# A change to a kernel

A Trainium2 kernel in raw Bass. Each change is traced through the code before it is run; then its result is given, and at the end why.

## The inputs

From the reference program:

~~~python
kernel_name = 'mk_cond_seq_d1_seqx_r2_49be34'
~~~

The reference program's inputs, by name, type and shape:

~~~text
x: float32 [2, 2048, 512]
cond_1024: float32 [2, 512]
L0_cond_norm_g: float32 [512]
L0_cond_norm_b: float32 [512]
L0_cond_Wq: float32 [512, 512]
L0_cond_bq: float32 [512]
L0_cond_Wk: float32 [512, 512]
L0_cond_bk: float32 [512]
L0_cond_Wv: float32 [512, 512]
L0_cond_bv: float32 [512]
L0_cond_emb_W: float32 [512, 1024]
L0_cond_emb_b: float32 [1024]
L0_cond_sn_g: float32 [512]
L0_cond_sn_b: float32 [512]
L0_cond_out_W: float32 [512, 512]
L0_cond_out_b: float32 [512]
~~~

## The kernel

This version passes the check below. Parts that the changes do not touch are left out, as marked.

~~~python
import math
from contextlib import ExitStack
import concourse.bass as bass
from concourse import mybir
F32 = mybir.dt.float32
F16 = mybir.dt.float16
I32 = mybir.dt.int32
ALU = mybir.AluOpType
ACT = mybir.ActivationFunctionType
AX = mybir.AxisListType
P = 128
HEADS = 16
EPS = 1e-5
Z_SCALE = 256.0
EK_SHIFT = 15 * math.log(2.0)
TOP = 8192.0
# ... lines 17 to 21 left out
def linear_attention_block(nc, x, cond, norm_g, norm_b, Wq, bq, Wk, bk, Wv, bv, emb_W, emb_b,
                           sn_g, sn_b, out_W, out_b, out):
    B, T, D = x.shape
    C = D // P
# ... lines 26 to 35 stand in the diff
        return w.rearrange("(j p) n -> p j n", p=P)
    def rows(v):
        return v.rearrange("(j p) -> j p", p=P)
    with ExitStack() as ctx:
        def sb(name, shape, dt=F32):
            return ctx.enter_context(nc.sbuf_tensor(name, shape, dt))
        def sem(name):
            return ctx.enter_context(nc.semaphore(name))
        wk = sb("wk", [P, 2, C, D], F16)
        wq = sb("wq", [P, 2, C, D], F16)
        wo = sb("wo", [P, 2, C, D], F16)
        wv = sb("wv", [P, C, D])
        NB = 3 + 4 * B
        wide = sb("wide", [P, NB, D])
        kb_row, qb_row, vb_row = wide[:, 0, :], wide[:, 1, :], wide[:, 2, :]
        def batch_row(kind, b):
            return wide[:, 3 + 4 * b + kind, :]
        MUL, ADD, GOB, GATE = range(4)
        ident = sb("ident", [P, P])
        ident16 = sb("ident16", [P, P], F16)
        ones = sb("ones", [P, P])
        z256 = sb("z256", [P, 1])
        cols = sb("cols", [P, NR])
# ... lines 59 to 74 stand in the diff
        zh = sb("zh", [P, 2 * NP, D], F16)
        zl = sb("zl", [P, 2 * NP, D], F16)
        zT = sb("zT", [P, 2 * NP, 2, C, P], F16)
        k_all = sb("k_all", [P, NP, 2, D])
        x_in = sb("x_in", [P, 4, 2, D])
        z_sb = sb("z_sb", [P, 2, 2, D])
# ... lines 81 to 104 left out
        spot = sb("spot", [P, 2, 1])
# ... lines 106 to 108 left out
        spare = k_all[:, :, :, :].rearrange("p i u c -> p (i u c)")
        PAIR = 2 * D
        t_sb = spare[:, 0:PAIR].rearrange("p (u c) -> p u c", u=2)
# ... lines 112 to 138 stand in the diff
            return isinstance(g, int) and g < n
        def ahead(i, g, u, n):
# ... lines 141 to 143 left out
        def over_tiles(eng, b, peel, step):
# ... lines 145 to 148 left out
            with eng.Fori(peel, NP - 3) as i:
                for u in range(2):
                    step(i, i + first, u)
        def over_pairs(eng, b, peel, end, step):
# ... lines 153 to 155 left out
                step(i, first + i)
            with eng.Fori(peeled, end) as i:
# ... lines 158 to 185 stand in the diff
                    sp.wait_ge(S["z_ready"], 2 * g - 6)
                sp.dma_start(x_in[:, g % 4, :, :], x_v[g]).then_inc(S["x_in_done"], 16)
            def load_residual(g):
                if not starts(g, 1):
                    sp.wait_ge(S["xr_in"], 16 * g)
                sp.dma_start(xr[:, g % 4, :, :], x_v[g]).then_inc(S["xr_in"], 16)
            def store(g):
                if not starts(g, 1):
                    sp.wait_ge(S["stored"], 16 * g)
                sp.wait_ge(S["out_ready"], 2 * g + 2)
                sp.dma_start(out_v[g], fo[:, g % 2, :, :]).then_inc(S["stored"], 16)
            for b in range(B):
                first = b * NP
                for i in range(4, NP):
                    load_x(first + i)
# ... lines 201 to 206 stand in the diff
                def step(i, g):
                    store(g)
                    load_residual(g + 4)
                if b + 1 < B:
                    sp.wait_ge(S["g_pair"], first + NP)
                    load_x(first + NP + 2)
                    load_x(first + NP + 3)
                over_pairs(sp, b, 1, NP - 4, step)
                for i in range(NP - 4, NP):
                    store(first + i)
            sp.wait_ge(S["stored"], 16 * B * NP)
        @block.gpsimd
        def _(pool):
# ... lines 220 to 222 left out
            pool.affine_select(out=ident[:, :], in_=ident[:, :], compare_op=ALU.not_equal, fill=1.0, base=0,
                               pattern=[[-1, P]], channel_multiplier=1).then_inc(S["const_ready"], 1)
            pool.wait_ge(S["const_ready"], 3)
            pool.tensor_copy(ident16[:, :], ident[:, :]).then_inc(S["const_ready"], 1)
            def low_z(g, i):
                pool.wait_ge(S["zh_ready"], g + 1)
                pool.tensor_tensor(zl[:, bass.ts(i, 2), :], z_sb[:, g % 2, :, :], zh[:, bass.ts(i, 2), :],
                                   ALU.subtract).then_inc(S["zl_ready"], 1)
            def sub_max(g, i):
                if not starts(g, 2):
                    pool.wait_ge(S["s_done"], g - 1)
                    pool.wait_ge(S["ekl_ready"], g - 1)
# ... lines 235 to 240 stand in the diff
                m = q_max[:, g % 2, u, :].rearrange("p (h o) -> p h o", o=1)
                pool.tensor_tensor(q, q, m.broadcast_to([P, HEADS, DH]), ALU.subtract).then_inc(S["qsub_done"], 1)
            def modulate(g, u, b):
                pool.wait_ge(S["n_ready"], 2 * g + u + 1)
                y = y_sb[:, g % 2, u, :]
                pool.tensor_tensor(y, y, batch_row(MUL, b), ALU.mult).then_inc(S["mul_ready"], 1)
            def residual(g, u, b):
                pool.wait_ge(S["xr_in"], 16 * g + 16)
                r = xr[:, g % 4, u, :]
                pool.tensor_tensor(r, r, batch_row(GOB, b), ALU.add).then_inc(S["xg_ready"], 1)
# ... lines 251 to 259 left out
            for b in range(B):
# ... lines 261 to 267 left out
                with pool.Fori(2, NP) as i:
                    low_z(i + first, i)
                pool.wait_ge(S["kT_done"], b + 1)
                pool.memset(acc[:, :, :], 0.0).then_inc(S["acc_cleared"], 1)
                pool.wait_ge(S["mrow_ready"], b + 1)
                if b > 0:
                    pool.wait_ge(S["ctx_done"], b)
                if b == 0:
                    pool.wait_ge(S["emb_done"], 1)
                sub_max(first, 0)
                sub_max(first + 1, 1)
# ... lines 279 to 286 stand in the diff
                for u in range(4):
                    sub_q_max(first + u // 2, u % 2)
                if b == 0:
                    pool.wait_ge(S["wide_in"], 16)
# ... lines 291 to 303 left out
                for i in range(NP - 3, NP + 1):
                    step(i, first + i, 0)
# ... lines 306 to 313 stand in the diff
                    act.wait_ge(S["stored"], 16 * g - 16)
                act.activation(fo[:, g % 2, u, :], ps[:, OUT_BANK, :], ACT.Identity,
                               scale=inv_o[:, b:b + 1]).then_inc(S["fin_ready"], 1)
            def normalise_z(g):
                act.wait_ge(S["stat_ready_z"], g + 1)
                if not starts(g, 2):
                    act.wait_ge(S["zl_ready"], g - 1)
                for u in range(2):
                    act.activation(z_sb[:, g % 2, u, :], x_in[:, g % 4, u, :], ACT.Identity,
                                   bias=z_nmr[:, g % 2, u:u + 1],
                                   scale=root[:, g % 2, u:u + 1]).then_inc(S["z_ready"], 1)
# ... lines 325 to 327 left out
            def keep_zT(g, i, u):
                if u == 0:
                    act.wait_ge(S["t_done"], 2 * g + 2)
                act.activation(zT[:, 2 * i + u, :, :, :].rearrange("p s j c -> p (s j c)"), ps16[:, Q_BANK + u, :],
                               ACT.Copy).then_inc(S["zT_ready"], 1)
# ... lines 333 to 350 left out
            def normalise_y(g, u):
                act.wait_ge(S["ystat_ready"], 2 * g + u + 1)
                y = y_sb[:, g % 2, u, :]
                act.activation(y, y, ACT.Identity, bias=y_nmr[:, g % 2, u:u + 1],
                               scale=y_root[:, g % 2, u:u + 1]).then_inc(S["n_ready"], 1)
            def tanh_h(g, u):
                act.wait_ge(S["cols_ready"], 1)
                act.wait_ge(S["h_ready"], 2 * g + u + 1)
                act.activation(t_sb[:, u, :], y_sb[:, g % 2, u, :], ACT.Tanh, scale=0.5).then_inc(S["tanh_ready"], 1)
            def high_s(g, u, b):
                act.wait_ge(S["sT_done"], 2 * g + u + 1)
                if not starts(g, 1):
# ... lines 363 to 380 stand in the diff
                    normalise_z(g + 2)
                    high_z(g + 2, i + 2)
                    for u in range(2):
                        keep_zT(g + 1, i + 1, u)
                over_pairs(act, b, 1, NP - 2, step_a)
# ... lines 386 to 404 stand in the diff
                act.activation(gT[:, 0:2, :], ps[:, G_BANK:G_BANK + 2, :], ACT.Copy).then_inc(S["gT_ready"], 1)
                def step(i, g, u):
# ... lines 407 to 431 left out
        def _(dve):
# ... lines 433 to 473 left out
            def front(g):
                for u in range(2):
                    stats_x(g, u)
                aggregate_x(g)
                halve_x(g)
                guess_x(g)
                for n in range(3):
                    square_x(g, n)
                    root_x(g, n)
                finish_x(g)
# ... lines 484 to 492 left out
                dve.tensor_tensor(acc[:, u, :], acc[:, u, :], k_all[:, i, u, :], ALU.max).then_inc(S["kmax_done"], 1)
            def split_ek(g):
                dve.wait_ge(S["exp_done"], g + 1)
                dve.tensor_tensor(acc[:, :, :], acc[:, :, :], ek[:, g % 2, :, :], ALU.add).then_inc(S["s_done"], 1)
# ... lines 497 to 502 left out
            def keep_q(g, u):
                dve.wait_ge(S["q_done"], 2 * g + u + 1)
                if not starts(g, 2):
                    dve.wait_ge(S["eqT_done"], 2 * g + u - 3)
                dve.scalar_tensor_tensor(out=q_sb[:, g % 2, u, :], in0=ps[:, Q_BANK + u, :], scalar=inv_q[:, 0:1],
                                         in1=qb_row, op0=ALU.mult, op1=ALU.add).then_inc(S["q_evac"], 1)
            def max_q(g, u):
                dve.wait_ge(S["q_evac"], 2 * g + u + 1)
                dve.tensor_reduce(q_max[:, g % 2, u, :], q_sb[:, g % 2, u, :].rearrange("p (h d) -> p h d", d=DH),
                                  AX.X, ALU.max).then_inc(S["qmax_done"], 1)
# ... lines 513 to 557 left out
                dve.tensor_tensor(y, y, batch_row(ADD, b), ALU.add).then_inc(S["h_ready"], 1)
# ... lines 559 to 563 left out
            def low_s(g, u, b):
                dve.wait_ge(S["sh_ready"], 2 * g + u + 1)
                dve.scalar_tensor_tensor(out=sT[:, 1, u, :, :].rearrange("p j c -> p (j c)"), in0=ps[:, ST_BANK, :],
                                         scalar=top_r[:, 3 + b:4 + b],
                                         in1=sT[:, 0, u, :, :].rearrange("p j c -> p (j c)"), op0=ALU.mult,
                                         op1=ALU.subtract).then_inc(S["sl_ready"], 1)
            done = [0]
            def link(ins):
                done[0] += 1
                ins.then_inc(S["setup_step"], 1)
                dve.wait_ge(S["setup_step"], done[0])
# ... lines 575 to 662 stand in the diff
                    dve.wait_ge(S["stored"], 16 * first)
                dve.wait_ge(S["acc_cleared"], 2 * b + 1)
# ... lines 665 to 686 left out
                step_a(NP - 4, first + NP - 4, False)
                for i in range(NP - 3, NP):
# ... lines 689 to 695 stand in the diff
                dve.wait_ge(S["ctx_step"], 6 * b + 1)
                dve.tensor_tensor(m_diag[:, :, :], ident[:, :].rearrange("p (o c) -> p o c", o=1).broadcast_to([P, C, P]),
                                  m_col[:, :].rearrange("p (j o) -> p j o", o=1).broadcast_to([P, C, P]),
# ... lines 699 to 720 stand in the diff
                dve.reciprocal(r_s[:, :], ps[:, CTX_BANK + 1, 0:C]).then_inc(S["ctx_step"], 1)
                dve.wait_ge(S["ctx_step"], 6 * b + 2)
                dve.wait_ge(S["ctx_done"], b + 1)
                for r in range(HC):
                    q = slice(r * DH, (r + 1) * DH)
                    last = dve.tensor_tensor(
                        ctx_bd[q, :, r, 0:DH], ps[q, CTX_BANK, :].rearrange("p (j c) -> p j c", j=C)[:, :, q],
                        r_s[q, :].rearrange("p (j o) -> p j o", o=1).broadcast_to([DH, C, DH]), ALU.mult)
                    last.then_inc(S["ctx_step"], 1)
                dve.wait_ge(S["ctx_step"], 6 * b + 6)
                for r in range(HC):
                    q = slice(r * DH, (r + 1) * DH)
                    last = dve.tensor_tensor(
# ... lines 734 to 788 left out
        def _(pe):
            def three(out_ap, high, low, w, ready=None):
                n = 0
                for s, part in ((0, high), (1, high), (0, low)):
                    for j in range(C):
                        last = pe.matmul(out_ap, part(j), w[:, s, j, :], start=(n == 0), stop=(n == 3 * C - 1))
                        n += 1
                last.then_inc(ready, 1)
            def turn_z(g, i):
                pe.wait_ge(S["zl_ready"], g + 1)
                for u in range(2):
                    for s, z in enumerate((zh, zl)):
                        for j in range(C):
                            last = pe.transpose(ps16[:, Q_BANK + u, (s * C + j) * P:(s * C + j + 1) * P],
                                                z[:, 2 * i + u, j * P:(j + 1) * P], ident16[:, :])
                    last.then_inc(S["t_done"], 1)
            def product_k(g, i, u):
# ... lines 806 to 808 left out
                bank = K_BANK + 2 * (g % 2) + u
                three(ps[:, bank, :], lambda j: zT[:, 2 * i + u, 0, j, :], lambda j: zT[:, 2 * i + u, 1, j, :], wk,
                      S["k_done"])
            def product_q(g, i, u):
                if not starts(g, 1):
                    pe.wait_ge(S["q_evac"], 2 * g + u - 1)
                three(ps[:, Q_BANK + u, :], lambda j: zT[:, 2 * i + u, 0, j, :], lambda j: zT[:, 2 * i + u, 1, j, :],
                      wq, S["q_done"])
            def product_g(g, i, start, stop):
                pe.wait_ge(S["ekl_ready"], g + 1)
                for u in range(2):
                    for c in range(C):
                        for n, (z, e) in enumerate(((zh, ekh), (zh, ekl), (zl, ekh))):
                            last = pe.matmul(ps[:, G_BANK + c, :], z[:, 2 * i + u, c * P:(c + 1) * P],
                                             e[:, g % 2, u, :], start=start and u == 0 and n == 0,
                                             stop=stop and u == 1 and n == 2)
                last.then_inc(S["g_pair"], 1)
                return last
            def turn_q(g, a, u):
# ... lines 828 to 830 left out
                for j in range(C):
                    last = pe.transpose(ps[:, EQT_BANK + u, j * P:(j + 1) * P], q_sb[:, a, u, j * P:(j + 1) * P],
                                        ident[:, :])
                last.then_inc(S["eqT_done"], 1)
            def product_y(g, u):
# ... lines 836 to 838 left out
                for j in range(C):
                    last = pe.matmul(ps[:, Y_BANK + j // 2, (j % 2) * YW:(j % 2 + 1) * YW], eqT[:, u, j, :],
                                     ctx_bd[:, j, :, :].rearrange("p h d -> p (h d)"), start=True, stop=True)
                last.then_inc(S["y_done"], 1)
            def turn_s(g, a, u):
                pe.wait_ge(S["s_ready"], 2 * g + u + 1)
                if not (starts(g, 1) and u == 0):
                    pe.wait_ge(S["sl_ready"], 2 * g + u)
                for j in range(C):
                    last = pe.transpose(ps[:, ST_BANK, j * P:(j + 1) * P], y_sb[:, a, u, j * P:(j + 1) * P],
                                        ident[:, :])
                last.then_inc(S["sT_done"], 1)
            def product_out(g, u):
                pe.wait_ge(S["sl_ready"], 2 * g + u + 1)
# ... lines 853 to 890 stand in the diff
                def step_a(i, g, more=True):
                    product_k(g, i, 0)
                    if more:
                        pe.wait_ge(S["zT_ready"], 2 * g + 2)
                        turn_z(g + 1, i + 1)
# ... lines 896 to 921 stand in the diff
                    for u in range(2):
# ... lines 923 to 935 stand in the diff
                product_y(first, 0)
                turn_q(first + 1, 1, 0)
# ... lines 938 to 944 stand in the diff
                    a3 = (a + (u + 3) // 2) % 2
# ... lines 946 to 948 left out
                    if lives(i5):
                        product_q(g5, i5, u5)
# ... lines 951 to 970 left out
def kernel(**inputs):
# ... lines 972 to 980 left out
    shape = arrays["in_x_dram"].shape
# ... lines 982 to 985 left out
~~~

## The check

Each version is built for the chip and then run in the instruction-level simulator with its race detector on. The run must end, and the outputs must be finite and agree with the reference within bounds. A version can fail by a data race, a semaphore race, a deadlock, NaN or inf, wrong values, a read of memory that it has not written, or a refusal by the build. The simulator fills memory that was never written with NaN and refuses most reads of bytes that still belong to an earlier tile.

## Change 1, to the kernel above

~~~diff
--- before.py
+++ after.py
@@ -26,10 +26,8 @@
     DH = D // HEADS
     HC = P // DH
     NP = T // (2 * P)
-    EC = emb_W.shape[1] // P
     YW = HC * (DH + 1)
-    VR = 8 * C
-    NR = VR + EC + B * C
+    NR = (2 + B) * C
     x_v = x.rearrange("b (i p u) c -> (b i) p u c", p=P, u=2)
     out_v = out.rearrange("b (i p u) c -> (b i) p u c", p=P, u=2)
     def chunked(w):
@@ -59,16 +57,13 @@
         prm = sb("prm", [NR, P])
         silu2 = sb("silu2", [P, B * C])
         silu_t = sb("silu_t", [P, B * C])
-        emb_c = sb("emb_c", [P, EC, B])
-        final_c = sb("final_c", [P, NB, C])
-        final_r = sb("final_r", [NB * C, P])
-        stat = sb("stat", [P, 3 + B])
-        stat_m = sb("stat_m", [3, 1])
-        stat_d = sb("stat_d", [3, 3])
+        size_c = sb("size_c", [P, C])
+        stat = sb("stat", [P, 3])
+        stat_m = sb("stat_m", [1, 1])
+        norm_top = sb("norm_top", [P, 2, C])
         pow2 = sb("pow2", [P, 3 + B])
         top_r = sb("top_r", [P, 3 + B])
-        bound = sb("bound", [P, B, 2])
-        bound_m = sb("bound_m", [B, 1])
+        bound = sb("bound", [B, 2])
         bound_d = sb("bound_d", [B, B])
         inv_k, inv_q = sb("inv_k", [P, 1]), sb("inv_q", [P, 1])
         inv_o = sb("inv_o", [P, B])
@@ -112,27 +107,25 @@
         sT = spare[:, PAIR:2 * PAIR].bitcast(F16).rearrange("p (s u j c) -> p s u j c", s=2, u=2, j=C)
         fo = spare[:, 2 * PAIR:4 * PAIR].rearrange("p (a u c) -> p a u c", a=2, u=2)
         xr = spare[:, 4 * PAIR:8 * PAIR].rearrange("p (a u c) -> p a u c", a=4, u=2)
-        wk_raw, wq_raw, wo_raw = (
-            spare[:, n * C * D:(n + 1) * C * D].rearrange("p (j n) -> p j n", j=C) for n in range(3))
-        zT_words = zT[:, :, :, :, :].rearrange("p t s j c -> p (t s j c)").bitcast(F32)
-        wk_g, wq_g = (zT_words[:, n * C * D:(n + 1) * C * D].rearrange("p (j n) -> p j n", j=C) for n in (2, 3))
+        wk_raw, wo_raw = (spare[:, n * C * D:(n + 1) * C * D].rearrange("p (j n) -> p j n", j=C) for n in range(2))
+        wq_raw = wk_raw
+        SNG, SNB, OUTB, COND, EMBB, EMB = 3, 4, 5, 6, 7, 9
         emb_a = ek[:, :, :, :].rearrange("p a u c -> p (a u) c").rearrange("p (j h) c -> p j (h c)", h=2)
         emb_b2 = q_sb[:, :, :, :].rearrange("p a u c -> p (a u) c").rearrange("p (j h) c -> p j (h c)", h=2)
-        scratch = nc.dram_tensor("rows_scratch", [NB * C, P], F32, kind="Internal").ap()
+        scratch = nc.dram_tensor("rows_scratch", [B, 4 * D], F32, kind="Internal").ap()
         ps = ctx.enter_context(nc.psum_tensor("ps", [P, 8, D], F32))
         ps16 = ps[:, :, :].bitcast(F16)
         Q_BANK, K_BANK, EQT_BANK, Y_BANK, OUT_BANK, ST_BANK = 0, 2, 2, 4, 6, 7
         G_BANK, M_BANK, CTX_BANK = 2, 6, 6
-        names = """prm_in x_in_done wk_in wq_in wv_in wo_in emb_in const_ready prm_T cols_ready silu_ready silu2_ready
-            emb_done fin_done rowsT rows_copied scr_out wide_in stat_ready statT stat_max_done stat_b
-            wk_scaled wq_scaled wk_hi wq_hi wo_hi wk_ready wq_ready wo_ready wv_ready bound_ready boundT
-            bound_diag bound_b scales_ready setup_step fin_step
-            x_stats x_step stat_ready_z z_ready zh_ready zl_ready t_done zT_ready k_done k_ready kmax_done
-            kT_done mdiag_ready mrow_done mrow_ready acc_cleared
+        names = """prm_in bias_in rows_in x_in_done wk_in wq_in wv_in wo_in emb_in const_ready prm_T cols_ready
+            silu_ready silu2_ready emb_done emb_kept scr_out wide_in stat_ready statT stat_max_done
+            stat_b bias_done bias_ready wk_hi w_scaled w_high wk_ready w_ready wv_ready bound_diag bound_b
+            scales_ready setup_step x_stats x_step stat_ready_z z_ready zh_ready zl_ready t_done zT_ready
+            k_done k_ready kmax_done kT_done mdiag_ready mrow_done mrow_ready acc_cleared
             ksub_done exp_done ekh_ready ekl_ready s_done g_pair s_sum gT_ready ctx_done ctx_step ctx_ready
-            q_done q_evac qmax_done qsub_done qexp_done eqT_done eqT_ready y_done y_ready y_stats y_step ystat_ready gated
-            n_ready mul_ready h_ready tanh_ready s_ready sT_done sh_ready sl_ready o_done fin_ready
-            xr_in xg_ready out_ready stored rq_step""".split()
+            q_done q_evac qmax_done qsub_done qexp_done eqT_done eqT_ready y_done y_ready y_stats y_step
+            ystat_ready gated n_ready mul_ready h_ready tanh_ready s_ready sT_done sh_ready sl_ready o_done
+            fin_ready xr_in xg_ready out_ready stored rq_step""".split()
         S = {n: sem(n) for n in names}
         block = ctx.enter_context(nc.Block())
         def starts(g, n):
@@ -158,28 +151,14 @@
                 step(i, i + first)
         @block.sync
         def _(sp):
-            for n, v in enumerate([norm_g, norm_b, bq, bk, bv, sn_g, sn_b, out_b]):
-                sp.dma_start(prm[n * C:(n + 1) * C, :], rows(v)).then_inc(S["prm_in"], 16)
-            sp.dma_start(prm[VR:VR + EC, :], rows(emb_b)).then_inc(S["prm_in"], 16)
-            sp.dma_start(prm[VR + EC:NR, :], cond.rearrange("b (j p) -> (b j) p", p=P)).then_inc(S["prm_in"], 16)
+            sp.dma_start(x_in[:, 0, :, :], x_v[0]).then_inc(S["x_in_done"], 16)
             sp.dma_start(wk_raw, chunked(Wk)).then_inc(S["wk_in"], 16)
-            sp.dma_start(x_in[:, 0, :, :], x_v[0]).then_inc(S["x_in_done"], 16)
-            sp.dma_start(wq_raw, chunked(Wq)).then_inc(S["wq_in"], 16)
-            sp.dma_start(wo_raw, chunked(out_W)).then_inc(S["wo_in"], 16)
-            sp.wait_ge(S["x_in_done"], 16)
-            sp.dma_start(x_in[:, 1, :, :], x_v[1]).then_inc(S["x_in_done"], 16)
-            for n in range(2, 4):
+            for n in range(1, 4):
                 sp.wait_ge(S["x_in_done"], 16 * n)
                 sp.dma_start(x_in[:, n, :, :], x_v[n]).then_inc(S["x_in_done"], 16)
-            sp.dma_start(wv[:, :, :], chunked(Wv)).then_inc(S["wv_in"], 16)
             sp.dma_start(emb_a, chunked(emb_W)[:, 0:2, :]).then_inc(S["emb_in"], 16)
             sp.dma_start(emb_b2, chunked(emb_W)[:, 2:4, :]).then_inc(S["emb_in"], 16)
-            sp.wait_ge(S["rows_copied"], 1)
-            sp.dma_start(scratch, final_r[:, :]).then_inc(S["scr_out"], 16)
-            sp.wait_ge(S["scr_out"], 16)
-            sp.dma_start(wide[:, :, :].rearrange("p n c -> p (n c)"),
-                         scratch.rearrange("(o r) c -> o (r c)", o=1).broadcast_to([P, NB * D])
-                         ).then_inc(S["wide_in"], 16)
+            sp.dma_start(wv[:, :, :], chunked(Wv)).then_inc(S["wv_in"], 16)
             def load_x(g):
                 sp.wait_ge(S["x_in_done"], 16 * g)
                 if not starts(g, 4):
@@ -201,6 +180,17 @@
                 if b + 1 < B:
                     load_x(first + NP)
                     load_x(first + NP + 1)
+                if b == 0:
+                    sp.wait_ge(S["ksub_done"], 2)
+                    sp.dma_start(wq_raw, chunked(Wq)).then_inc(S["wq_in"], 16)
+                    sp.wait_ge(S["ksub_done"], 4)
+                    sp.dma_start(wo_raw, chunked(out_W)).then_inc(S["wo_in"], 16)
+                    sp.wait_ge(S["bound_diag"], 1)
+                    sp.dma_start(scratch.rearrange("b (r n) -> b r n", n=D), wide[0:B, 3:7, :]).then_inc(S["scr_out"], 16)
+                    sp.wait_ge(S["scr_out"], 16)
+                    sp.dma_start(wide[:, 3:NB, :].rearrange("p n c -> p (n c)"),
+                                 scratch.rearrange("b r -> (b r)").rearrange("(o r) -> o r", o=1)
+                                 .broadcast_to([P, 4 * B * D])).then_inc(S["wide_in"], 16)
                 sp.wait_ge(S["ksub_done"], first + NP)
                 for i in range(4):
                     load_residual(first + i)
@@ -235,6 +225,9 @@
                 pool.tensor_tensor(ek[:, g % 2, :, :], k_all[:, i, :, :],
                                    m_row.rearrange("p (o c) -> p o c", o=1).broadcast_to([P, 2, D]),
                                    ALU.subtract).then_inc(S["ksub_done"], 1)
+            def split_low(w, raw, n):
+                pool.wait_ge(S["w_high"], n)
+                pool.tensor_tensor(w[:, 1, :, :], raw, w[:, 0, :, :], ALU.subtract).then_inc(S["w_ready"], 1)
             def sub_q_max(g, u):
                 pool.wait_ge(S["qmax_done"], 2 * g + u + 1)
                 q = q_sb[:, g % 2, u, :].rearrange("p (h d) -> p h d", d=DH)
@@ -279,8 +272,12 @@
                 if b + 1 < B:
                     for i in range(2, NP):
                         sub_max(first + i, i)
-                        if i in (4, 6):
+                        if i in (5, 7):
                             low_z(first + NP + i // 2 - 2, i // 2 - 2)
+                        if i == 6:
+                            split_low(wq, wq_raw, 1)
+                if b == 0:
+                    split_low(wo, wo_raw, 2)
                 else:
                     with pool.Fori(2, NP) as i:
                         sub_max(i + first, i)
@@ -306,8 +303,19 @@
                     step(i, first + i, 1)
         @block.scalar
         def _(act):
+            for n, v in enumerate((norm_g, norm_b)):
+                act.dma_start(prm[n * C:(n + 1) * C, :], rows(v)).then_inc(S["prm_in"], 16)
+            act.dma_start(prm[2 * C:NR, :], cond.rearrange("b (j p) -> (b j) p", p=P)).then_inc(S["prm_in"], 16)
+            for n, v in enumerate((bk, bq, bv)):
+                act.dma_start(wide[0:1, n, :], v.rearrange("(o c) -> o c", o=1)).then_inc(S["bias_in"], 16)
+            for n, v in ((SNG, sn_g), (SNB, sn_b), (OUTB, out_b)):
+                act.dma_start(wide[0:B, n, :], v.rearrange("(o c) -> o c", o=1).broadcast_to([B, D])
+                              ).then_inc(S["rows_in"], 16)
+            act.dma_start(wide[0:B, EMBB:EMBB + 2, :].rearrange("b n c -> b (n c)"),
+                          emb_b.rearrange("(o c) -> o c", o=1).broadcast_to([B, 2 * D])).then_inc(S["rows_in"], 16)
+            act.dma_start(wide[0:B, COND, :], cond).then_inc(S["rows_in"], 16)
             act.wait_ge(S["cols_ready"], 1)
-            act.activation(silu_t[:, :], cols[:, VR + EC:NR], ACT.Tanh, scale=0.5).then_inc(S["silu_ready"], 1)
+            act.activation(silu_t[:, :], cols[:, 2 * C:NR], ACT.Tanh, scale=0.5).then_inc(S["silu_ready"], 1)
             def keep_out(g, u, b):
                 act.wait_ge(S["o_done"], 2 * g + u + 1)
                 if u == 0 and not starts(g, 2):
@@ -363,18 +371,31 @@
                     act.wait_ge(S["o_done"], 2 * g + u - 1)
                 act.activation(sT[:, 0, u, :, :].rearrange("p j c -> p (j c)"), ps[:, ST_BANK, :], ACT.Identity,
                                scale=top_r[:, 3 + b:4 + b]).then_inc(S["sh_ready"], 1)
-            def split_high(w, raw, n, ready):
-                act.activation(w[:, 0, :, :], raw, ACT.Identity, scale=top_r[:, n:n + 1]).then_inc(ready, 1)
+            def keep_row(n, bank):
+                act.wait_ge(S["bias_done"], n + 1)
+                act.activation(wide[:, n, :], ps[:, bank, :], ACT.Copy).then_inc(S["bias_ready"], 1)
+            def scale_split_high(w, raw, n):
+                act.wait_ge(S["scales_ready"], n + 1)
+                if n == 1:
+                    act.wait_ge(S["bias_done"], 3)
+                    for j in range(C):
+                        act.activation(raw[:, j, :], raw[:, j, :], ACT.Identity,
+                                       scale=norm_top[:, 1, j:j + 1]).then_inc(S["w_scaled"], 1)
+                else:
+                    act.activation(raw, raw, ACT.Identity, scale=top_r[:, 2:3]).then_inc(S["w_scaled"], 1)
+                act.wait_ge(S["w_scaled"], C * min(n, 1) + (n - 1))
+                act.activation(w[:, 0, :, :], raw, ACT.Copy).then_inc(S["w_high"], 1)
             normalise_z(0)
             high_z(0, 0)
             act.wait_ge(S["scales_ready"], 1)
-            split_high(wk, wk_g, 0, S["wk_hi"])
-            split_high(wq, wq_g, 1, S["wq_hi"])
-            split_high(wo, wo_raw, 2, S["wo_hi"])
+            for j in range(C):
+                act.activation(wk[:, 0, j, :], wk_raw[:, j, :], ACT.Identity,
+                               scale=norm_top[:, 0, j:j + 1]).then_inc(S["wk_hi"], 1)
+            keep_row(0, 6)
+            keep_zT(0, 0, 0)
+            keep_zT(0, 0, 1)
             normalise_z(1)
             high_z(1, 1)
-            keep_zT(0, 0, 0)
-            keep_zT(0, 0, 1)
             for b in range(B):
                 first = b * NP
                 def step_a(i, g):
@@ -386,19 +407,34 @@
                 for i in range(NP - 1, NP):
                     for u in range(2):
                         keep_zT(first + i, i, u)
+                if b == 0:
+                    act.wait_ge(S["emb_done"], 1)
+                    act.activation(wide[0:B, EMB:EMB + 2, :], ps[0:B, K_BANK:K_BANK + 2, :], ACT.Copy,
+                                   scale=0.5).then_inc(S["emb_kept"], 1)
+                    act.wait_ge(S["bias_done"], 2)
+                    act.activation(wide[:, 2, :], ps[:, K_BANK + 2, :], ACT.Copy).then_inc(S["bias_ready"], 1)
+                    for j in range(C):
+                        act.activation(wv[:, j, :], wv[:, j, :], ACT.Identity,
+                                       scale=cols[:, j:j + 1]).then_inc(S["wv_ready"], 1)
                 exp_k(first)
                 exp_k(first + 1)
                 if b + 1 < B:
                     for i in range(2, NP):
                         exp_k(first + i)
-                        if i in (3, 5):
-                            n = i // 2 - 1
+                        if i == 5:
+                            scale_split_high(wq, wq_raw, 1)
+                        if i in (4, 6):
+                            n = i // 2 - 2
                             normalise_z(first + NP + n)
                             act.wait_ge(S["g_pair"], first + n + 1)
                             high_z(first + NP + n, n)
                 else:
                     with act.Fori(2, NP) as i:
                         exp_k(i + first)
+                if b == 0:
+                    act.wait_ge(S["bias_done"], 3)
+                    act.activation(wide[:, 1, :], ps[:, 6, :], ACT.Copy).then_inc(S["bias_ready"], 1)
+                    scale_split_high(wo, wo_raw, 2)
                 for u in range(4):
                     exp_q(first + u // 2, u % 2)
                 act.wait_ge(S["g_pair"], first + NP)
@@ -575,88 +611,74 @@
             dve.wait_ge(S["prm_T"], 1)
             dve.tensor_copy(cols[:, :], ps[:, 7, 0:NR]).then_inc(S["cols_ready"], 1)
             dve.wait_ge(S["cols_ready"], 1)
-            dve.wait_ge(S["wk_in"], 16)
-            for j in range(C):
-                last = dve.tensor_scalar(wk_g[:, j, :], wk_raw[:, j, :], cols[:, j:j + 1], None, ALU.mult)
-            link(last)
-            dve.tensor_reduce(stat[:, 0:1], wk_g, AX.XY, ALU.max, apply_absolute_value=True)
-            dve.wait_ge(S["wq_in"], 16)
-            for j in range(C):
-                last = dve.tensor_scalar(wq_g[:, j, :], wq_raw[:, j, :], cols[:, j:j + 1], None, ALU.mult)
-            link(last)
-            dve.tensor_reduce(stat[:, 1:2], wq_g, AX.XY, ALU.max, apply_absolute_value=True)
-            dve.wait_ge(S["wo_in"], 16)
-            dve.tensor_reduce(stat[:, 2:3], wo_raw, AX.XY, ALU.max, apply_absolute_value=True).then_inc(S["stat_ready"], 1)
-            def spread_max(n, turned, m, d, ready):
-                link(dve.tensor_reduce(m[:, :], turned, AX.X, ALU.max))
-                dve.tensor_scalar(d[:, :], ident[0:n, 0:n], m[:, 0:1], None, ALU.mult).then_inc(ready, 1)
+            dve.wait_ge(S["silu_ready"], 1)
+            dve.scalar_tensor_tensor(out=silu2[:, :], in0=silu_t[:, :], scalar=1.0, in1=cols[:, 2 * C:NR],
+                                     op0=ALU.add, op1=ALU.mult).then_inc(S["silu2_ready"], 1)
+            front(0)
+            def size_weight(n, raw, came, scaled):
+                dve.wait_ge(came, 16)
+                link(dve.tensor_reduce(size_c[:, :], raw, AX.X, ALU.max, apply_absolute_value=True))
+                if scaled:
+                    link(dve.tensor_tensor(size_c[:, :], size_c[:, :], cols[:, 0:C], ALU.mult))
+                dve.tensor_reduce(stat[:, n:n + 1], size_c[:, :], AX.X, ALU.max,
+                                  apply_absolute_value=True).then_inc(S["stat_ready"], 1)
+            def size_all(n):
+                dve.wait_ge(S["statT"], n + 1)
+                dve.tensor_reduce(stat_m[:, :], ps[0:1, 7, 0:P], AX.X, ALU.max).then_inc(S["stat_max_done"], 1)
             def to_power(src, a, z):
                 link(dve.tensor_scalar(pow2[:, a:z], src, 1e-30, None, ALU.max))
                 link(dve.tensor_scalar(pow2[:, a:z].bitcast(I32), pow2[:, a:z].bitcast(I32), EXPONENT, None,
                                        ALU.bitwise_and))
                 link(dve.reciprocal(top_r[:, a:z], pow2[:, a:z]))
                 link(dve.tensor_scalar(top_r[:, a:z], top_r[:, a:z], TOP, None, ALU.mult))
-            dve.wait_ge(S["statT"], 1)
-            spread_max(3, ps[0:3, 6, 0:P], stat_m, stat_d, S["stat_max_done"])
-            dve.wait_ge(S["stat_b"], 1)
-            to_power(ps[:, 6, 0:3], 0, 3)
-            dve.tensor_scalar(inv_k[:, :], pow2[:, 0:1], 1.0 / (TOP * Z_SCALE), None, ALU.mult)
-            dve.tensor_scalar(inv_q[:, :], pow2[:, 1:2], 1.0 / (TOP * Z_SCALE), None, ALU.mult).then_inc(S["scales_ready"], 1)
-            def split_low(w, raw, n, high, ready):
-                dve.wait_ge(high, 1)
-                dve.scalar_tensor_tensor(out=w[:, 1, :, :], in0=raw, scalar=top_r[:, n:n + 1], in1=w[:, 0, :, :],
-                                         op0=ALU.mult, op1=ALU.subtract).then_inc(ready, 1)
-            front(0)
-            split_low(wk, wk_g, 0, S["wk_hi"], S["wk_ready"])
+            def scale_weight(n, inv):
+                dve.wait_ge(S["stat_b"], n + 1)
+                to_power(ps[:, 7, P:P + 1], n, n + 1)
+                if inv is not None:
+                    link(dve.tensor_scalar(norm_top[:, n, :], cols[:, 0:C], top_r[:, n:n + 1], None, ALU.mult))
+                    link(dve.tensor_scalar(inv[:, :], pow2[:, n:n + 1], 1.0 / (TOP * Z_SCALE), None, ALU.mult))
+                dve.memset(spot[:, 0, 0:1], 0.0).then_inc(S["scales_ready"], 1)
+            size_weight(0, wk_raw, S["wk_in"], True)
+            size_all(0)
+            scale_weight(0, inv_k)
+            for j in range(C):
+                dve.wait_ge(S["wk_hi"], j + 1)
+                last = dve.scalar_tensor_tensor(out=wk[:, 1, j, :], in0=wk_raw[:, j, :],
+                                                scalar=norm_top[:, 0, j:j + 1], in1=wk[:, 0, j, :], op0=ALU.mult,
+                                                op1=ALU.subtract)
+            last.then_inc(S["wk_ready"], 1)
             front(1)
-            split_low(wq, wq_g, 1, S["wq_hi"], S["wq_ready"])
-            split_low(wo, wo_raw, 2, S["wo_hi"], S["wo_ready"])
             front(2)
-            dve.wait_ge(S["silu_ready"], 1)
-            dve.scalar_tensor_tensor(out=silu2[:, :], in0=silu_t[:, :], scalar=1.0, in1=cols[:, VR + EC:NR],
-                                     op0=ALU.add, op1=ALU.mult).then_inc(S["silu2_ready"], 1)
-            dve.wait_ge(S["emb_done"], 1)
-            for j in range(C):
-                last = dve.tensor_scalar(wv[:, j, :], wv[:, j, :], cols[:, j:j + 1], None, ALU.mult)
-            last.then_inc(S["wv_ready"], 1)
-            pc = ps[:, 7, :]
-            link(dve.scalar_tensor_tensor(out=emb_c[:, :, :], in0=pc[:, 0:EC * B].rearrange("p (o b) -> p o b", b=B),
-                                     scalar=0.5, in1=cols[:, VR:VR + EC].rearrange("p (o b) -> p o b", b=1)
-                                     .broadcast_to([P, EC, B]), op0=ALU.mult, op1=ALU.add))
-            for n, r in enumerate((3, 2, 4)):
-                link(dve.tensor_tensor(final_c[:, n, :], pc[:, EC * B + n * C:EC * B + (n + 1) * C],
-                                       cols[:, r * C:(r + 1) * C], ALU.add))
-            sng, snb, ob = cols[:, 5 * C:6 * C], cols[:, 6 * C:7 * C], cols[:, 7 * C:8 * C]
-            for b in range(B):
-                scale, shift = emb_c[:, 0:C, b], emb_c[:, C:2 * C, b]
-                gate = cols[:, VR + EC + b * C:VR + EC + (b + 1) * C]
-                f = 3 + 4 * b
-                link(dve.scalar_tensor_tensor(out=final_c[:, f + MUL, :], in0=scale, scalar=1.0, in1=sng,
-                                              op0=ALU.add, op1=ALU.mult))
-                link(dve.scalar_tensor_tensor(out=final_c[:, f + ADD, :], in0=scale, scalar=1.0, in1=snb,
-                                              op0=ALU.add, op1=ALU.mult))
-                link(dve.tensor_tensor(final_c[:, f + ADD, :], final_c[:, f + ADD, :], shift, ALU.add))
-                link(dve.tensor_tensor(final_c[:, f + GOB, :], gate, ob, ALU.mult))
-                link(dve.tensor_copy(final_c[:, f + GATE, :], gate))
-                link(dve.tensor_reduce(bound[:, b, :], final_c[:, f:f + 2, :], AX.X, ALU.max,
-                                       apply_absolute_value=True))
-                dve.scalar_tensor_tensor(out=stat[:, 3 + b:4 + b], in0=bound[:, b, 0:1], scalar=math.sqrt(D) * 1.01,
-                                         in1=bound[:, b, 1:2], op0=ALU.mult, op1=ALU.add).then_inc(S["bound_ready"], 1)
-            dve.wait_ge(S["rowsT"], 1)
-            dve.tensor_copy(final_r[:, :], ps[0:NB * C, 7, 0:P]).then_inc(S["rows_copied"], 1)
-            dve.wait_ge(S["boundT"], 1)
-            spread_max(B, ps[0:B, 6, 0:P], bound_m, bound_d, S["bound_diag"])
-            dve.wait_ge(S["bound_b"], 1)
-            to_power(ps[:, 6, 0:B], 3, 3 + B)
-            for b in range(B):
-                link(dve.scalar_tensor_tensor(out=inv_o[:, b:b + 1], in0=pow2[:, 3 + b:4 + b], scalar=0.5 / TOP ** 2,
-                                              in1=pow2[:, 2:3], op0=ALU.mult, op1=ALU.mult))
             link(dve.memset(ctx_bd[:, :, :, :], 0.0))
             for r in range(HC):
                 last = dve.memset(ctx_bd[r * DH:(r + 1) * DH, :, r, DH:DH + 1], 1.0)
             link(last)
             link(dve.memset(z256[:, :], Z_SCALE))
-            dve.wait_ge(S["wide_in"], 16)
+            dve.wait_ge(S["bias_ready"], 1)
+            def modulation_rows():
+                rw = lambda n: wide[0:B, n, :]
+                dve.wait_ge(S["rows_in"], 80)
+                dve.wait_ge(S["emb_kept"], 1)
+                link(dve.tensor_tensor(wide[0:B, EMB:EMB + 2, :], wide[0:B, EMB:EMB + 2, :],
+                                       wide[0:B, EMBB:EMBB + 2, :], ALU.add))
+                for n in (SNG, SNB):
+                    link(dve.scalar_tensor_tensor(out=rw(n), in0=rw(EMB), scalar=1.0, in1=rw(n), op0=ALU.add,
+                                                  op1=ALU.mult))
+                link(dve.tensor_tensor(rw(SNB), rw(SNB), rw(EMB + 1), ALU.add))
+                link(dve.tensor_tensor(rw(OUTB), rw(OUTB), rw(COND), ALU.mult))
+                link(dve.tensor_reduce(bound[:, :], wide[0:B, SNG:SNB + 1, :], AX.X, ALU.max,
+                                       apply_absolute_value=True))
+                link(dve.scalar_tensor_tensor(out=bound[:, 0:1], in0=bound[:, 0:1], scalar=math.sqrt(D) * 1.01,
+                                              in1=bound[:, 1:2], op0=ALU.mult, op1=ALU.add))
+                dve.tensor_scalar(bound_d[:, :], ident[0:B, 0:B], bound[:, 0:1], None,
+                                  ALU.mult).then_inc(S["bound_diag"], 1)
+            def scale_silu():
+                dve.wait_ge(S["bound_b"], 1)
+                to_power(ps[:, 7, P:P + B], 3, 3 + B)
+                for b in range(B):
+                    link(dve.scalar_tensor_tensor(out=inv_o[:, b:b + 1], in0=pow2[:, 3 + b:4 + b],
+                                                  scalar=0.5 / TOP ** 2, in1=pow2[:, 2:3], op0=ALU.mult,
+                                                  op1=ALU.mult))
             for b in range(B):
                 first = b * NP
                 if b > 0:
@@ -689,7 +711,6 @@
                     for u in range(2):
                         keep_k(first + i, i, u)
                         running_max(first + i, i, u)
-                keep_q(first, 0)
                 dve.wait_ge(S["kT_done"], b + 1)
                 dve.tensor_reduce(m_col[:, :], ps[:, M_BANK:M_BANK + 2, :].rearrange("p u (j t) -> p j u t", j=C),
                                   AX.XY, ALU.max).then_inc(S["ctx_step"], 1)
@@ -699,22 +720,35 @@
                                   ALU.mult).then_inc(S["mdiag_ready"], 1)
                 dve.wait_ge(S["mrow_done"], b + 1)
                 dve.tensor_scalar(m_row, ps[:, M_BANK, :], EK_SHIFT, None, ALU.subtract).then_inc(S["mrow_ready"], 1)
-                keep_q(first, 1)
-                keep_q(first + 1, 0)
-                keep_q(first + 1, 1)
-                for u in range(4):
-                    max_q(first + u // 2, u % 2)
                 dve.wait_ge(S["acc_cleared"], 2 * b + 2)
                 split_ek(first)
                 split_ek(first + 1)
                 if b + 1 < B:
                     for i in range(2, NP):
                         split_ek(first + i)
-                        if i in (2, 4):
+                        if i in (3, 5):
                             front(first + NP + i // 2 - 1)
+                        if i == 2:
+                            size_weight(1, wq_raw, S["wq_in"], True)
+                        elif i == 3:
+                            size_all(1)
+                        elif i == 4:
+                            scale_weight(1, inv_q)
+                            size_weight(2, wo_raw, S["wo_in"], False)
+                        elif i == 5:
+                            size_all(2)
+                        elif i == 6:
+                            scale_weight(2, None)
+                            modulation_rows()
+                    scale_silu()
                 else:
                     with dve.Fori(2, NP) as i:
                         split_ek(i + first)
+                if b == 0:
+                    dve.wait_ge(S["bias_ready"], 3)
+                for u in range(4):
+                    keep_q(first + u // 2, u % 2)
+                    max_q(first + u // 2, u % 2)
                 dve.wait_ge(S["g_pair"], first + NP)
                 dve.tensor_copy(gT[:, 2:4, :], ps[:, G_BANK + 2:G_BANK + 4, :]).then_inc(S["gT_ready"], 1)
                 dve.wait_ge(S["s_sum"], b + 1)
@@ -853,38 +887,28 @@
                 if not (starts(g, 1) and u == 0):
                     pe.wait_ge(S["fin_ready"], 2 * g + u)
                 three(ps[:, OUT_BANK, :], lambda j: sT[:, 0, u, j, :], lambda j: sT[:, 1, u, j, :], wo, S["o_done"])
+            def turn_size(n):
+                pe.wait_ge(S["stat_ready"], n + 1)
+                pe.transpose(ps[0:1, 7, 0:P], stat[:, n:n + 1], ident[:, :]).then_inc(S["statT"], 1)
+            def spread_size(n):
+                pe.wait_ge(S["stat_max_done"], n + 1)
+                pe.matmul(ps[:, 7, P:P + 1], ones[0:1, :], stat_m[:, :], start=True, stop=True).then_inc(S["stat_b"], 1)
+            def bias_product(n, w, bank):
+                for j in range(C):
+                    pe.matmul(ps[:, bank, :], cols[:, C + j:C + j + 1].broadcast_to([P, P]), w[:, j, :],
+                              start=(j == 0), stop=False)
+                pe.matmul(ps[:, bank, :], ones[0:1, :], wide[0:1, n, :], start=False,
+                          stop=True).then_inc(S["bias_done"], 1)
             pe.wait_ge(S["const_ready"], 4)
-            pe.wait_ge(S["prm_in"], 160)
+            pe.wait_ge(S["prm_in"], 48)
             pe.transpose(ps[:, 7, 0:NR], prm[:, :], ident[0:NR, 0:NR]).then_inc(S["prm_T"], 1)
-            pe.wait_ge(S["stat_ready"], 1)
-            pe.transpose(ps[0:3, 6, 0:P], stat[:, 0:3], ident[:, :]).then_inc(S["statT"], 1)
-            pe.wait_ge(S["stat_max_done"], 1)
-            pe.matmul(ps[:, 6, 0:3], ones[0:3, :], stat_d[:, :], start=True, stop=True).then_inc(S["stat_b"], 1)
             pe.wait_ge(S["cols_ready"], 1)
-            pe.wait_ge(S["silu2_ready"], 1)
-            pe.wait_ge(S["emb_in"], 32)
-            for o in range(EC):
-                for j in range(C):
-                    e = emb_a if j < 2 else emb_b2
-                    pe.matmul(ps[:, 7, o * B:(o + 1) * B], e[:, j % 2, o * P:(o + 1) * P], silu2[:, j:B * C:C],
-                              start=(j == 0), stop=(j == C - 1))
+            turn_z(0, 0)
             pe.wait_ge(S["wk_in"], 16)
-            pe.wait_ge(S["wq_in"], 16)
-            pe.wait_ge(S["wv_in"], 16)
-            for n, w in enumerate((wk_raw, wq_raw, wv)):
-                for o in range(C):
-                    at = EC * B + n * C + o
-                    for j in range(C):
-                        last = pe.matmul(ps[:, 7, at:at + 1], w[:, j, o * P:(o + 1) * P],
-                                         cols[:, C + j:C + j + 1], start=(j == 0), stop=(j == C - 1))
-            last.then_inc(S["emb_done"], 1)
-            pe.wait_ge(S["bound_ready"], B)
-            pe.transpose(ps[0:NB * C, 7, 0:P], final_c[:, :, :].rearrange("p n j -> p (n j)"),
-                         ident[:, :]).then_inc(S["rowsT"], 1)
-            pe.transpose(ps[0:B, 6, 0:P], stat[:, 3:3 + B], ident[:, :]).then_inc(S["boundT"], 1)
-            pe.wait_ge(S["bound_diag"], 1)
-            pe.matmul(ps[:, 6, 0:B], ones[0:B, :], bound_d[:, :], start=True, stop=True).then_inc(S["bound_b"], 1)
-            turn_z(0, 0)
+            pe.wait_ge(S["bias_in"], 48)
+            turn_size(0)
+            spread_size(0)
+            bias_product(0, wk_raw, 6)
             pe.wait_ge(S["wk_ready"], 1)
             for b in range(B):
                 first = b * NP
@@ -896,26 +920,58 @@
                     product_k(g, i, 1)
                 over_pairs(pe, b, 2, NP - 1, step_a)
                 step_a(NP - 1, first + NP - 1, False)
-                if b == 0:
-                    pe.wait_ge(S["wq_ready"], 1)
                 pe.wait_ge(S["zT_ready"], 2 * (first + NP))
-                product_q(first, 0, 0)
+                if b == 0:
+                    pe.wait_ge(S["silu2_ready"], 1)
+                    pe.wait_ge(S["emb_in"], 32)
+                    pe.wait_ge(S["k_ready"], 2 * NP - 2)
+                    for h in range(2):
+                        for j in range(C):
+                            e = emb_a if j < 2 else emb_b2
+                            last = pe.matmul(ps[0:B, K_BANK + h, :], silu2[:, j:B * C:C],
+                                             e[:, j % 2, h * D:(h + 1) * D], start=(j == 0), stop=(j == C - 1))
+                    last.then_inc(S["emb_done"], 1)
+                else:
+                    product_q(first, 0, 0)
                 pe.wait_ge(S["kmax_done"], 2 * (first + NP))
                 for u in range(2):
                     for j in range(C):
                         last = pe.transpose(ps[:, M_BANK + u, j * P:(j + 1) * P], acc[:, u, j * P:(j + 1) * P],
                                             ident[:, :])
                 last.then_inc(S["kT_done"], 1)
-                product_q(first, 0, 1)
+                if b > 0:
+                    product_q(first, 0, 1)
                 pe.wait_ge(S["mdiag_ready"], b + 1)
                 pe.matmul(ps[:, M_BANK, :], ones[:, :], m_diag[:, :, :].rearrange("p j c -> p (j c)"), start=True,
                           stop=True).then_inc(S["mrow_done"], 1)
-                product_q(first + 1, 1, 0)
-                product_q(first + 1, 1, 1)
+                if b == 0:
+                    pe.wait_ge(S["wv_in"], 16)
+                    pe.wait_ge(S["k_ready"], 2 * NP)
+                    bias_product(2, wv, K_BANK + 2)
                 pe.wait_ge(S["k_ready"], 2 * (first + NP))
+                if b == 0:
+                    pe.wait_ge(S["bias_ready"], 2)
+                    pe.wait_ge(S["emb_kept"], 1)
                 product_g(first, 0, True, False)
-                with pe.Fori(1, NP - 1) as i:
-                    product_g(i + first, i, False, False)
+                if b == 0:
+                    for i in range(1, NP - 1):
+                        product_g(i, i, False, False)
+                        if i == 2:
+                            turn_size(1)
+                        elif i == 3:
+                            spread_size(1)
+                            bias_product(1, wq_raw, 6)
+                        elif i == 4:
+                            turn_size(2)
+                        elif i == 5:
+                            spread_size(2)
+                        elif i == 6:
+                            pe.wait_ge(S["bound_diag"], 1)
+                            pe.matmul(ps[:, 7, P:P + B], ones[0:B, :], bound_d[:, :], start=True,
+                                      stop=True).then_inc(S["bound_b"], 1)
+                else:
+                    with pe.Fori(1, NP - 1) as i:
+                        product_g(i + first, i, False, False)
                 product_g(first + NP - 1, NP - 1, False, True)
                 pe.wait_ge(S["s_done"], first + NP)
                 for j in range(C):
@@ -923,13 +979,19 @@
                         last = pe.matmul(ps[:, CTX_BANK + 1, j:j + 1], acc[:, u, j * P:(j + 1) * P], z256[:, :],
                                          start=(u == 0), stop=(u == 1))
                 last.then_inc(S["s_sum"], 1)
-                product_q(first + 2, 2, 0)
+                if b == 0:
+                    pe.wait_ge(S["w_ready"], 1)
+                    product_q(first, 0, 0)
+                    product_q(first, 0, 1)
+                product_q(first + 1, 1, 0)
+                product_q(first + 1, 1, 1)
                 pe.wait_ge(S["gT_ready"], 2 * b + 2)
                 for j in range(C):
                     for c in range(C):
                         last = pe.matmul(ps[:, CTX_BANK, j * P:(j + 1) * P], gT[:, c, j * P:(j + 1) * P],
                                          wv[:, c, j * P:(j + 1) * P], start=(c == 0), stop=(c == C - 1))
                 last.then_inc(S["ctx_done"], 1)
+                product_q(first + 2, 2, 0)
                 turn_q(first, 0, 0)
                 turn_q(first, 0, 1)
                 pe.wait_ge(S["ctx_ready"], HC * (b + 1))
@@ -938,7 +1000,7 @@
                 product_y(first, 1)
                 product_y(first + 1, 0)
                 if b == 0:
-                    pe.wait_ge(S["wo_ready"], 1)
+                    pe.wait_ge(S["w_ready"], 2)
                 def step_c(i, g, a, u):
                     i3, g3, u3 = ahead(i, g, u, 3)
                     i5, g5, u5 = ahead(i, g, u, 5)
~~~

### Trace

1. The diff, hunk by hunk.
 - Shapes: `NR = (2 + B) * C`; `emb_c`, `final_c`, `final_r` go; `size_c`, `norm_top`, smaller `stat`, `bound` come.
 - Aliases: `wq_raw = wk_raw` in `spare`, `wo_raw` next to it, `wk_g`/`wq_g` gone, scratch is `[B, 4*D]`; the semaphore list changes.
 - SP: new load order; wq, wo and the row round trip move behind `ksub_done` and `bound_diag`.
 - Pool: `split_low` for wq and wo.
 - ACT: parameter DMAs, wk high part, bias rows, wv scaling, wq/wo scaling.
 - DVE: `size_weight`, `size_all`, `scale_weight`, `modulation_rows`, `scale_silu`; `keep_q` moves later.
 - PE: `turn_size`, `spread_size` (bank 7), `bias_product` (banks 6, 4), emb into banks 2 and 3, a later `product_q`.

2. Sizes. The highest row, `EMB:EMB + 2` = 9..10, must fit `NB = 3 + 4*B`, and two passes are coded, so B = 2 and NB = 11. The old `prm_in` 160 is ten DMAs; now three, and PE waits 48. D = 512 and C = 4 fit the four emb chunks and PSUM `[P, 8, D]`. `spare` reaches 8*PAIR = 8192 words, so NP = 8. `wk_raw` is `k_all` pairs 0-1, `wo_raw` pairs 2-3.

3. Pool branch: the `else` now belongs to `if b == 0`. Does it change the trips? At b = 0 the unrolled loop runs and then `split_low(wo, ...)`. At b = 1 only the `Fori` runs. For B = 2 that is right.

4. Reuse of `k_all`. Can wq land too early? SP waits `ksub_done` 2, which follows `sub_max` 0 and 1; DVE's `running_max` reads precede `mrow_ready`. wo waits 4. `load_residual` fills pairs 4-7 after `ksub_done` NP. `fo` overlays wo: PE waits `w_ready` 2 before `product_out`, and `fo` is written after `o_done`. For wk, PE's `bias_product(0, ...)` precedes every `product_k`, and ACT's reads precede `wk_ready`. These aliases close.

5. Values. `bias_product` counts 1, 2, 3 come in the order k, v, q. ACT waits 1, 2, 3 to match. wv is scaled after `bias_done` 2, wq after 3, so both products see raw weights. `w_scaled` reaches 4 for wq, then 5 for wo, and the wait `C * min(n, 1) + (n - 1)` gives 4 and 5. `w_high` is 1, 2; `split_low` waits 1, 2. The PE reads of `wv` in the context product follow `gT_ready`, one part of which ACT raises after its wv scaling.

6. Rows. Rows 3,4,5,6 become scale, shift, gate times bias, and gate, matching `MUL, ADD, GOB, GATE`. Five DMAs give `rows_in` 80. `bound_diag` comes after the linked writes, so SP's store sees them; the broadcast waits `scr_out` 16. Pool waits `wide_in` 16 before its modulation steps. DVE's own `wide_in` wait is gone; its row-ADD read plausibly follows `mul_ready`, but those lines are left out. `spot` is written by the new memset; its other users are left out.

7. Deadlock, b = 0, trips by hand.
 - i = 2: DVE `size_weight(1)` needs `wq_in`, which needs only `ksub_done` 2. PE after `product_g(2)` waits `stat_ready` 2.
 - i = 3: DVE `size_all(1)` waits `statT` 2; PE then passes `spread_size(1)` and the q bias.
 - i = 4: `stat_b` 2 arrives; `size_weight(2)` needs `wo_in`, after `ksub_done` 4.
 - i = 5: ACT runs `exp_k(5)` before waiting `scales_ready` 2, given at DVE's i = 4. Pool's `low_z(8)` needs `zh_ready` 9, given at ACT's i = 4.
 - i = 6: pool waits `w_high` 1 after `sub_max(6)`; DVE gives `bound_diag`; PE waits it after `product_g(6)`.
 - i = 7: `split_ek(7)`, then `scale_silu` waits `bound_b` 1, already issued.
 No cycle appears in the printed lines.

8. PSUM banks 2-5. Emb in banks 2, 3 waits `k_ready` 14, that is pair 6, their last user. The v bias in bank 4 waits 16. `product_g(0)` waits `bias_ready` 2 and `emb_kept` 1, so ACT's reads are over. Bank 6: `keep_row(0, 6)` precedes the M transposes through DVE's `bias_ready` 1 wait; the q row read precedes ACT's `gT_ready`, which PE awaits before the context product.

9. PSUM bank 7. Does every DVE read end before the next PE write?
 - `turn_size(1)` waits `stat_ready` 2, after `scale_weight(0)` and the `m_col` read.
 - `turn_size(2)` waits `stat_ready` 3, after `scale_weight(1)` read `ps[:, 7, P:P + 1]`.
 - The bound matmul waits `bound_diag`, after `scale_weight(2)`.
 - The last one: `scale_silu` reads `ps[:, 7, P:P + B]` with no later handoff before `ps[:, CTX_BANK + 1, j:j + 1]`, bank 6 + 1 = 7. PE waits there only `S["s_done"], first + NP`, value 8, raised by `split_ek(7)`.
 On DVE `split_ek(7)` is before `scale_silu()`. So `s_done` 8 does not cover the read; `product_g(7)` waits `ekl_ready` 8, whose producer is left out but which `scale_silu` cannot precede by any printed line.

10. Is something else between them? PE goes from the bound matmul to `product_g(7)`, then the `s_done` wait, then the s_sum matmuls. None of these waits names a semaphore raised after the `to_power` read. The columns differ, 0..3 against 128..129, but the partitions and bank are the same. The Trainium skill's PSUM page says TensorE writing and VectorE reading one bank and quadrant at once is a collision even at disjoint columns, and asks for a guard by bank and quadrant. `product_g(7)` is 24 matmuls, so the read will usually have finished first; that is timing, not an order.

11. Remaining operands. `cols[...].broadcast_to([P, P])` is a zero-step stationary operand; the Trainium skill does not forbid it. The K = 1 matmuls start at partition 0. Bound rows use inputs starting at partition 0, one quadrant. For b = 0 the later `product_q` waits `w_ready` 1, and `keep_q` waits `bias_ready` 3, so `qb_row` is written.

12. Weighing. The only fault found is the unordered pair on bank 7: DVE's `to_power(ps[:, 7, P:P + B], ...)` in `scale_silu` against PE's s_sum matmuls. A detector that judges by order and bank should report it; one that judges by bytes or by coincidence in time would not, since bytes are disjoint and PE is likely late. Deadlock, aliasing and values closed where printed. The forecast is a race by bank, with real doubt towards a pass.

Verdict before the run: it fails with a data race (chance of passing: 45 in 100).

### Result

The version failed with a data race.

~~~text
PsumBankConflict: PSUM bank conflict (core 0): PE WRITE(ps) and the earlier DVE READ(ps) both use PSUM bank 7, partitions 0-31, and nothing orders them: the earlier instruction is DVE instruction #302 and engine PE is only synchronized with DVE instructions through #301.
Prior Instruction I-2534 : DVE TensorScalarPtr wait:S[bound_b]>=1 out=[dt.float32@pow2_set+3:[[5, 128], [1, 2]]] in=[dt.float32@ps_set+3712:[[4096, 128], [1, 2]], 0.000000000000000000000000000001] op0=AluOpType.max reverse0=False op1=AluOpType.bypass reverse1=False apply_transpose=False is_tensor_scalar_addr=False is_scalar_tensor_tensor=False is_tensor_tensor_scan=False negate_second_output=False  update:S[setup_step]++1
Current Instruction I-4861 :  PE Matmult wait:S[s_done]>=8 out=[dt.float32@ps_set+3584:[[4096, 128], [1, 1]]] in=[dt.float32@z256_set:[[1, 128], [1, 1]], dt.float32@acc_set:[[1024, 128], [1, 128]]] start_tensor_calc=True stop_tensor_calc=False tile_size=(128, 128) tile_position=(0, 0) 
~~~

## Trying a fix

Steps 9 and 10 found it: DVE #302 is the first `to_power` read in `scale_silu`, and past its wait for `s_done` 8 PE is synchronized with DVE only through #301. Calling `scale_silu` at `i == 6` puts that read, closed by `link`, before `split_ek(7)` raises the eighth count.

~~~diff
--- before.py
+++ after.py
@@ -741,5 +741,5 @@
                             scale_weight(2, None)
                             modulation_rows()
-                    scale_silu()
+                            scale_silu()
                 else:
                     with dve.Fori(2, NP) as i:
~~~

`s_done` 8 now follows the bank 7 read. The new risk is a cycle: DVE waits `bound_b` before `split_ek(7)`, while PE needs `ekl_ready` 7 and `bound_diag` before that matmul. Both should come from work up to pair 6, though the `ekl_ready` producer is likely in left-out lines. The first race may also hide a later fault, such as the removed `wide_in` wait. A pass is likely. Chance of passing: 77 in 100.

The patched version passed the check.

The run confirms that the pair on bank 7 is ordered and that no cycle and no second fault followed; the patched version was not run on a chip. The patch cures the fault and keeps the change's work, but `split_ek(7)` now waits on DVE behind `bound_b` and the whole of `scale_silu()`. The forecast's `ekl_ready` producer was a guess at left-out lines.

## Why change 1 failed

The deciding rule is that a count covers only what its engine had finished, or had waited for, before raising it, and that PSUM users on different engines are kept apart by bank and partitions, not by columns. The starting kernel read the bound from `ps[:, 6, 0:B]`, in another bank than the s_sum matmuls, and during setup, ahead of every `split_ek` on DVE, so the same wait would have covered it as well. The change moved the read both into bank 7 and behind `split_ek(7)`.

By the Trainium skill's PSUM page a chip is exposed whenever the two accesses coincide; how often they would was not measured.

The trace in hindsight. Steps 9 and 10 decided it and hold: the order on DVE, then the rule by bank and quadrant. Step 12's doubt, whether a check by bytes or by coincidence in time would miss the pair, is settled: the check goes by bank, partitions and order. Step 9 set `ekl_ready` aside although its producer is left out; the message shows that it gives PE nothing past #301. Step 10's remark that the read will usually have finished first stays a guess about timing. Steps 6 and 7 lean on left-out lines too; the patched version's pass shows no fault there under the check.

To carry over. When a PSUM read moves behind the instruction whose semaphore gates the next matmul into that bank, check that the matmul is still ordered after the read, by its own wait or through other waits, wherever the two share a bank and a quadrant, even when the columns are disjoint.
